# A change to a kernel

A Trainium2 kernel in raw Bass. Each change is traced through the code before it is run; then its result is given, and at the end why.

## The inputs

From the reference program:

~~~python
kernel_name = 'mk_adj_preln_d2_adj_r2_0a3ae3'
_drawn_inputs = setup_inputs
def setup_inputs(seed: int=0):
    np.random.seed(seed)
    _w = jnp.asarray
    def _rec_inputs():
        import jax
        import jax.numpy as jnp
        _gk = jax.random.key(seed)
        x = -9.806e-05 + 1 * jax.random.normal(jax.random.fold_in(_gk, 1), (4096, 64), jnp.float32)
        _a = jax.random.bernoulli(jax.random.fold_in(_gk, 2), 0.000976562, (4096, 4096))
        _a = jnp.logical_or(_a, jnp.swapaxes(_a, -1, -2))
        _a = jnp.logical_or(_a, jnp.eye(4096, dtype=bool))
        adj = _a.astype(jnp.int32)
        return (x, adj)
    x, adj = _rec_inputs()
    def _L0_gnn_setup():
        import jax, jax.numpy as jnp
        import numpy as np
        ALPHA = 0.2
        NEG_BIG = -9000000000000000.0
        key = jax.random.key(seed)
        k1, k2, k3, k4, k5 = jax.random.split(key, 5)
        N, M, F_in, F_out = (4096, 4096, 64, 64)
        item_embs = jax.random.normal(k1, (N, F_in), dtype=jnp.float32)
        entity_embs = jax.random.normal(k2, (M, F_in), dtype=jnp.float32)
        adj = jax.random.randint(k3, (N, M), 0, 2, dtype=jnp.int32)
        W = jax.random.normal(k4, (F_in, F_out), dtype=jnp.float32)
        a = jax.random.normal(k5, (2 * F_out, 1), dtype=jnp.float32)
        return {'item_embs': item_embs, 'entity_embs': entity_embs, 'adj': adj, 'W': W, 'a': a}
    _L0_gnn_all = _L0_gnn_setup()
    _L0_gnn_in = {k: v for k, v in _L0_gnn_all.items() if k in ('entity_embs', 'W', 'a')}
    del _L0_gnn_all
    def _L1_gnn_setup():
        import jax, jax.numpy as jnp
        import numpy as np
        N = 8192
        D = 64
        key = jax.random.key(seed)
        kx, ka = jax.random.split(key)
        x = jax.random.normal(kx, (N, D), dtype=jnp.float32)
        adj = jax.random.randint(ka, (N, N), 0, 2, dtype=jnp.int32)
        return {'x': x, 'adj': adj}
    _L1_gnn_all = _L1_gnn_setup()
    _L1_gnn_in = {k: v for k, v in _L1_gnn_all.items() if k in ()}
    del _L1_gnn_all
    return {'x': x, 'adj': adj, 'L0_gnn_entity_embs': _L0_gnn_in['entity_embs'], 'L0_gnn_W': _L0_gnn_in['W'], 'L0_gnn_a': _L0_gnn_in['a']}
def setup_inputs(seed=0):
    import zlib
    import numpy as np
    out = dict(_drawn_inputs(seed))
    spreads = {}
    factors = {}
    for name, (base, spread) in spreads.items():
        noise = np.random.default_rng([zlib.crc32(name.encode()), seed]).standard_normal(out[name].shape)
        drawn = base * np.exp(spread * noise) if base else spread * noise
        out[name] = jnp.asarray(drawn.astype(out[name].dtype))
    for name, factor in factors.items():
        out[name] = (out[name] * factor).astype(out[name].dtype)
    return out
~~~

## The kernel

This version passes the check below. Parts that the changes do not touch are left out, as marked.

~~~python
from contextlib import ExitStack
import concourse.bass as bass
from concourse import mybir
P = 128
F32 = mybir.dt.float32
BF16 = mybir.dt.bfloat16
FP8 = mybir.dt.float8e4
I32 = mybir.dt.int32
U16 = mybir.dt.uint16
ALU = mybir.AluOpType
ACT = mybir.ActivationFunctionType
X = mybir.AxisListType.X
ALPHA = 0.2
# ... lines 14 to 20 stand in the diff
KC = 32
STEPS = 18
SHIFT = 13
# ... lines 24 to 45 stand in the diff
    NP = NH // 2
    NT = M // P
    IT = N // P
    NQ = NT // 4
    first = [sum(HALVES[:b]) for b in range(NB + 1)]
    chunk0 = [f * NQ for f in first]
    NC = chunk0[NB]
    STEPS_ALL = NB * NT
    def width(b):
        return HALVES[b] * HALF
    def tile_at(b, jt):
        return COLUMNS[b][jt // SUB] * SUB + jt % SUB
    def place(b, j):
        return COLUMNS[b].index(j)
    def tiles(b):
        return 4 // HALVES[b]
    def block_of(q):
        return max(b for b in range(NB) if chunk0[b] <= q)
    def step_of(p):
        b = block_of(p)
        return b * NT + (p - chunk0[b]) * tiles(b)
# ... lines 67 to 87 stand in the diff
        def sb(name, shape, dt):
            return ctx.enter_context(nc.sbuf_tensor(name, shape, dt))
        def ps(name, shape, dt=F32):
            return ctx.enter_context(nc.psum_tensor(name, shape, dt))
        def sem(name):
            return ctx.enter_context(nc.semaphore(name))
        am = sb("am", [P, RING, CHUNK], BF16)
        edge = sb("edge", [P, EDGES, 2 * CHUNK], FP8)
        part = sb("part", [P, len(VISITS), HALF], F32)
        yp = sb("yp", [P, YS, 2 * HALF], F32)
# ... lines 98 to 100 left out
        xs = sb("xs", [P, NP, HALF], F32)
        h0 = sb("h0", [P, NP, HALF], F32)
        enta = sb("enta", [P, NT, D + 1], F32)
        h3 = sb("h3", [P, IT, 3 * D], BF16)
        gtab = sb("gtab", [P, NT, KC], BF16)
        num = sb("num", [P, HALF], F32)
        ta = sb("ta", [P, HALF], F32)
        tm = sb("tm", [P, HALF], F32)
        rs = sb("rs", [P, HALF], F32)
        rows = sb("rows", [P, HALF], F32)
        mats = sb("mats", [P, 4, P], F32)
        eyeb = sb("eyeb", [P, P], BF16)
        onesf = sb("onesf", [P, P], F32)
        onesb = sb("onesb", [P, P], BF16)
        w8 = sb("w8", [P, P], F32)
        w8s = sb("w8s", [P, 2], F32)
# ... lines 117 to 120 left out
        wt_sb = sb("wt_sb", [D, 2 * D], F32)
        a_sb = sb("a_sb", [D, 2], F32)
        wrow = sb("wrow", [P, D], F32)
        tcol = sb("tcol", [P, NT], F32)
        t8neg = sb("t8neg", [P, NT], F32)
        tbias = sb("tbias", [P, NT], F32)
        kq = sb("kq", [P, 4, NT], F32)
        pw = sb("pw", [P, NT], I32)
# ... lines 129 to 132 left out
        s8c = sb("s8c", [P, IT], F32)
        esum = sb("esum", [P, 2, D + 1], F32)
        esp = sb("esp", [P, 2, D + 1], BF16)
        mhalf = sb("mhalf", [P, 2 * SUB], F32)
        rstd0 = sb("rstd0", [P, NP, 2 * SUB], F32)
# ... lines 138 to 147 left out
        inv = rows[D:P]
        lone = rows[0:3].bitcast(BF16)
        turn32 = gmax[D:P, 0:HALF]
        cols32 = turn32.rearrange("p (c k) -> p c k", k=32)[:, :, 0:1]
        prod = am[:, 18:22].rearrange("p c n -> p (c n)").bitcast(F32)[:, 0:NT * D].rearrange(
# ... lines 153 to 159 stand in the diff
        def edges(v):
            u = LOADED.index(v)
            if u < RINGED:
                flat = edge[:, u % EDGES]
            else:
                flat = am[:, ring_chunk(u) % RING].bitcast(FP8)
            return flat.rearrange("p (t i) -> p t i", t=4)
        def masks(v, i, s):
            if v in DIRECT:
                at = i % 2 * 2 * HALF + s * HALF
                return am[:, chunks_of(*ORDER[v])[i // 2] % RING, at:at + HALF]
            return edges(v)[:, i, s * HALF:(s + 1) * HALF]
        pa = ps("pa", [P, 4, HALF])
# ... lines 173 to 180 stand in the diff
        def bank_s(b, i):
            return (rowp, turned)[i]
        def bank_t(b, i):
            return (turned, rowp)[i]
        ld_w = sem("ld_w")
        ld_eye = sem("ld_eye")
        ld_ent = sem("ld_ent")
        ld_x = sem("ld_x")
        landed = [sem(f"landed{k}") for k in range(RING)]
# ... lines 190 to 196 stand in the diff
        arep_ready = sem("arep_ready")
        wrow_ps = sem("wrow_ps")
# ... lines 199 to 205 left out
        gtab_ready = sem("gtab_ready")
        tb_ready = sem("tb_ready")
        esum_ps = sem("esum_ps")
        esum_sb = sem("esum_sb")
# ... lines 210 to 217 left out
        h0_ready = sem("h0_ready")
        s8c_ps = sem("s8c_ps")
        s_col = sem("s_col")
# ... lines 221 to 233 left out
        pv_done = sem("pv_done")
        den_sb = sem("den_sb")
        num_sb = sem("num_sb")
# ... lines 237 to 253 left out
        h_ready = sem("h_ready")
# ... lines 255 to 258 left out
        def unit_of(j):
            return max(b for b in range(NB) if first[b] <= j) + 1
        def lanes(b):
            return slice(first[b] % 2 * D, first[b] % 2 * D + HALVES[b] * D)
        def pair(b):
            return first[b] // 2
        def natural(b):
            at = slice(first[b] * SUB, first[b + 1] * SUB)
# ... lines 267 to 276 stand in the diff
            for p in range(NP):
                sp.wait_ge(out_ready, p + 1)
                sp.dma_start(out[p], yp[:, p, 0:HALF]).then_inc(out_done, 16)
            sp.wait_ge(out_done, 16 * NP)
        @block.gpsimd
        def _(pool):
            g = nc.gpsimd
            steps = [0]
            def link(ins):
                steps[0] += 1
                ins.then_inc(pool_chain, 1)
                pool.wait_ge(pool_chain, steps[0])
            def load(q):
                if q == 18:
                    pool.wait_ge(m2_ready, 1)
                if q == 22:
                    pool.wait_ge(wrow_ps, 1)
                if q >= RING:
                    pool.wait_ge(y_made, step_past(q - RING))
# ... lines 296 to 315 stand in the diff
                link(g.iota(wk[k * KC:(k + 1) * KC], [[0, 1]], base=1, channel_multiplier=1,
                            allow_small_or_imprecise_dtypes=True))
            g.tensor_scalar(wk[:], wk[:], float(STEPS), 0.0, ALU.mult, ALU.add).then_inc(consts, 1)
            g.memset(onesf[:], 1.0).then_inc(consts, 1)
# ... lines 320 to 328 stand in the diff
            pool.wait_ge(w1_sb, 1)
            g.tensor_tensor(w8[:], onesf[:], w1c[:].to_broadcast([P, P]), ALU.mult).then_inc(w8_ready, 1)
            pool.wait_ge(ld_eye, 16)
            link(g.tensor_tensor(w8s[:], w1c[:].to_broadcast([P, 2]), mean2, ALU.mult))
            g.tensor_scalar(w8s[:], w8s[:], float(D), 0.0, ALU.mult, ALU.add).then_inc(w8_ready, 1)
            def spread_out(p):
                pool.wait_ge(var0_sb, p + 1)
                link(g.tensor_scalar(rstd0[:, p], rstd0[:, p], 1.0, EPS, ALU.mult, ALU.add))
                link(g.tensor_tensor(rstd0[:, p], rstd0[:, p], mhalf[:], ALU.pow))
                g.tensor_tensor(yp[:, p].rearrange("p (t k) -> p t k", k=P),
                                eyef.unsqueeze(1).to_broadcast([P, 2 * SUB, P]),
                                rstd0[:, p].unsqueeze(2).to_broadcast([P, 2 * SUB, P]), ALU.mult).then_inc(sd_ready, 1)
            for q in range(4, 8):
                load(q)
            for p in range(NP):
# ... lines 344 to 349 stand in the diff
            w = 2 * (D + 1)
            link(g.tensor_tensor(ta[:, 0:w], ta[:, 0:w], ta[:, w:2 * w], ALU.add))
            link(g.tensor_tensor(esum[:, 0], ta[:, 0:D + 1], ta[:, D + 1:w], ALU.add))
            link(g.tensor_copy(esp[:, 0], esum[:, 0]))
            link(g.tensor_tensor(esum[:, 0], esum[:, 0], esp[:, 0], ALU.subtract))
            link(third(0, esp[:, 1]))
            link(g.tensor_copy(esp[:, 0], esum[:, 0]))
            link(g.tensor_tensor(esum[:, 0], esum[:, 0], esp[:, 0], ALU.subtract))
            link(third(1, esum[:, 1]))
            link(g.tensor_tensor(esp[:, 1], esp[:, 1], esum[:, 1], ALU.add))
            link(g.tensor_copy(esp[:, 0], esum[:, 0]))
            link(third(2, esum[:, 1]))
            g.tensor_tensor(esp[:, 1], esp[:, 1], esum[:, 1], ALU.add).then_inc(esp_ready, 1)
            def deviations(b):
                pool.wait_ge(var_sb, b + 1)
                link(g.tensor_scalar(rstd[:], rstd[:], 1.0, EPS, ALU.mult, ALU.add))
                g.tensor_tensor(rstd[:], rstd[:], mhalf[:], ALU.pow).then_inc(rstd_ready, 1)
            def own(w):
# ... lines 368 to 383 stand in the diff
                    load_edges(u)
                    u += 1
                if b >= 1 and jt == FIN[b - 1]["vs"] + 1:
# ... lines 387 to 392 left out
            deviations(NB - 1)
            for w in OWN[6:]:
                own(w)
# ... lines 396 to 403 stand in the diff
            act.wait_ge(ld_eye, 16)
            sc.copy(eyeb[:], eyef).then_inc(eyeb_ready, 1)
            def s_rows(b, h):
                i = h - first[b]
                act.wait_ge(srow_ps, h + 1)
                if b >= 2 and i == 0:
                    act.wait_ge(y_made, (b - 1) * NT)
                sc.copy(s8b[:, b % 2, i * HALF:(i + 1) * HALF], bank_s(b, i)).then_inc(s8_ready, 1)
            def v_rows(b, h):
                i = h - first[b]
                act.wait_ge(vrow_ps, h + 1)
                if b >= 2 and i == 0:
                    act.wait_ge(am_ready, chunk0[b - 1])
                    act.wait_ge(lone_ready, b - 1)
                sc.copy(vx[:, b % 2, i * HALF:(i + 1) * HALF], bank_s(b, i)).then_inc(vx_ready, 1)
            def sums_out(b):
                act.wait_ge(pv_done, (b + 1) * NT)
# ... lines 421 to 434 stand in the diff
                act.wait_ge(neg_ready, b + 1)
                sc.activation(tm[:], tm[:], ACT.Exp, scale=-1.0).then_inc(expm_ready, 1)
            def squares(b):
                act.wait_ge(xc_ps, b + 1)
                sc.activation(tm[:], turned, ACT.Square).then_inc(sq_ready, 1)
                sc.activation(ta[:], turned, ACT.Relu).then_inc(relu_ready, 1)
            def variances(b):
# ... lines 442 to 444 left out
                sc.copy(rstd[:], rowp[:, 0:2 * SUB]).then_inc(var_sb, 1)
            def highs(b):
                hh, at = natural(b)
                act.wait_ge(hh_ready, b + 1)
                sc.copy(h3[:, at, 0:D], hh).then_inc(hi_ready, 1)
            def middles(b):
                hh, at = natural(b)
                act.wait_ge(rest_ready, b + 1)
                sc.copy(h3[:, at, D:2 * D], hh).then_inc(mid_ready, 1)
            def move_out(k):
                act.wait_ge(piece_done, VISITS[k] + 1)
                sc.copy(part[:, k], pb[:, 3]).then_inc(part_ready, 1)
            for p in range(NP):
                act.wait_ge(x0_ps, p + 1)
                sc.activation(yp[:, p, 0:HALF], pb[:, p], ACT.Square).then_inc(x0_sq, 1)
                sc.activation(h0[:, p], pb[:, p], ACT.Relu).then_inc(x0_relu, 1)
                act.wait_ge(var0_ps, p + 1)
# ... lines 462 to 476 stand in the diff
                act.wait_ge(y_made, n + 1)
# ... lines 478 to 486 stand in the diff
                        sums_out(b - 1)
                    if jt == f["e"]:
                        negatives(b - 1)
                    if jt == f["sq"]:
                        squares(b - 1)
                    if jt == f["vs"]:
                        variances(b - 1)
                    if jt == f["hi"]:
                        highs(b - 1)
                    if jt == f["mid"]:
                        middles(b - 1)
                for k, v in enumerate(VISITS):
                    if n == PIECE_AT[v] + 5:
                        move_out(k)
                if b + 1 < NB:
                    for i, h in enumerate(range(first[b + 1], first[b + 2])):
                        if jt == SROWS[b][i] + 1:
                            s_rows(b + 1, h)
                        if jt == VROWS[b] + 1:
                            v_rows(b + 1, h)
            sums_out(NB - 1)
            negatives(NB - 1)
            squares(NB - 1)
            variances(NB - 1)
            highs(NB - 1)
            middles(NB - 1)
        @block.vector
        def _(dve):
            v = nc.vector
            steps = [0]
            def link(ins):
                steps[0] += 1
                ins.then_inc(dve_chain, 1)
                dve.wait_ge(dve_chain, steps[0])
            def normed(p):
                dve.wait_ge(rstd0_ps, p + 1)
                dve.wait_ge(x0_relu, p + 1)
                v.tensor_tensor(h0[:, p], h0[:, p], pb[:, p], ALU.mult).then_inc(h0_ready, 1)
            dve.wait_ge(ld_w, 32)
            v.tensor_copy(arep, a_sb[:, 1:2].to_broadcast([D, P])).then_inc(arep_ready, 1)
# ... lines 527 to 548 left out
            link(v.tensor_scalar(kq[:, 0], kq[:, 1], ROUND, None, ALU.add))
            link(v.tensor_scalar(kq[:, 1], kq[:, 0], ROUND, None, ALU.subtract))
            v.tensor_scalar(pw[:], kq[:, 1], SHIFT * 2.0 ** 23, BASE * 2.0 ** 23, ALU.mult, ALU.add)
            dve.wait_ge(consts, 6)
            link(v.tensor_tensor(gtab[:], krow[:].unsqueeze(1).to_broadcast([P, NT, KC]),
                                 kq[:, 2].unsqueeze(2).to_broadcast([P, NT, KC]), ALU.is_equal))
            v.tensor_tensor(gtab[:], gtab[:], pw[:].bitcast(F32).unsqueeze(2).to_broadcast([P, NT, KC]),
                            ALU.mult).then_inc(gtab_ready, 1)
# ... lines 557 to 560 left out
            link(v.tensor_scalar(lim[:, 9:10], lim[:, 8:9], FLOOR, None, ALU.add))
            v.tensor_scalar(tbias[:], tcol[:], lim[:, 9:10], None, ALU.add).then_inc(tb_ready, 1)
            def read_sums(b):
                W = width(b)
                sums = pa[:, 0:HALVES[b]].rearrange("p k i -> p (k i)").bitcast(I32)
                dve.wait_ge(g_done, (b + 1) * NQ)
                if b >= 1:
                    dve.wait_ge(gt_ps, first[b])
                link(v.tensor_scalar(gmax[:, 0:W], sums, wk[:], None, ALU.min))
                v.scalar_tensor_tensor(out=gmax[:, 0:W], in0=sums, scalar=2.0 ** -23 / SHIFT, in1=gmax[:, 0:W],
                                       op0=ALU.mult, op1=ALU.add).then_inc(gmax_ready, 1)
            def largest(b, h):
                i = h - first[b]
                dve.wait_ge(gt_ps, h + 1)
                v.tensor_reduce(um[:, i * SUB:(i + 1) * SUB], bank_t(b, i).rearrange("p (c k) -> p c k", k=P),
                                X, ALU.max).then_inc(um_ready, 1)
# ... lines 577 to 583 stand in the diff
                link(v.scalar_tensor_tensor(out=vq[:, 2, 0:s], in0=vq[:, 0, 0:s], scalar=ALPHA, in1=vq[:, 1, 0:s],
                                            op0=ALU.mult, op1=ALU.max))
                link(v.tensor_scalar(vb[:, 0, 0:s], vq[:, 2, 0:s], -1.0, lim[:, 9:10], ALU.mult, ALU.subtract))
                link(v.scalar_tensor_tensor(out=vb[:, 1, 0:s], in0=vq[:, 3, 0:s], scalar=-8.0, in1=vb[:, 0, 0:s],
                                            op0=ALU.add, op1=ALU.max))
                link(v.tensor_tensor(vb[:, 2, 0:s].bitcast(U16), vb[:, 1, 0:s].bitcast(U16),
                                     unit[:, 0:s].bitcast(U16), ALU.bitwise_xor))
                if b >= 1:
                    dve.wait_ge(vrow_ps, first[b])
                v.tensor_tensor(vd[:, 0:s], eyeb[:].unsqueeze(1).to_broadcast([P, s, P]),
                                vb[:, 2, 0:s].unsqueeze(2).to_broadcast([P, s, P]), ALU.mult).then_inc(vd_ready, 1)
            def put_shift(b, c):
                q = chunk0[b] + c
                if c == 0:
                    dve.wait_ge(vx_ready, first[b + 1])
                for w in DIRECT:
                    if q in chunks_of(*ORDER[w]):
                        dve.wait_ge(piece_done, w + 1)
                at = am[:, q % RING].bitcast(U16).rearrange("p (t i) -> p t i", t=tiles(b))
                v.tensor_tensor(at, at, vx[:, b % 2, 0:width(b)].bitcast(U16).unsqueeze(1).to_broadcast(
                    [P, tiles(b), width(b)]), ALU.bitwise_xor).then_inc(am_ready, 1)
            def lone_rows(b):
# ... lines 606 to 617 stand in the diff
            def weighted(b):
                dve.wait_ge(inv_ps, b + 1)
                dve.wait_ge(num_sb, first[b + 1])
                if b >= 1:
                    dve.wait_ge(hn_ps, b)
                link(v.tensor_tensor(ta[:], num[:], turned, ALU.mult))
                v.tensor_tensor(ta[:], ta[:], h0[:, pair(b)], ALU.add).then_inc(a_ready, 1)
            def rows_on(b):
                p, r = pair(b), lanes(b)
                dve.wait_ge(expm_ready, b + 1)
                link(v.scalar_tensor_tensor(out=ta[:], in0=ta[:], scalar=0.0, in1=tm[:], op0=ALU.max, op1=ALU.add))
                v.tensor_tensor(xs[r, p], ta[r], xs[r, p], ALU.add).then_inc(c_ready, 1)
            def normed_again(b):
                m = HALVES[b]
                s = first[b] % 2
                dve.wait_ge(hn_ps, b + 1)
                dve.wait_ge(rstd_ready, b + 1)
                hh, at = natural(b)
                v.tensor_tensor(hh.rearrange("p (s c) d -> p c s d", s=m),
                                turned.rearrange("p (c s d) -> p c s d", c=SUB, d=D)[:, :, s:s + m],
                                rstd[:].rearrange("p (c s) -> p c s", s=2)[:, :, s:s + m].unsqueeze(3).to_broadcast(
                                    [P, SUB, m, D]), ALU.mult).then_inc(hh_ready, 1)
            def rests(b):
                hh, at = natural(b)
                dve.wait_ge(hi_ready, b + 1)
                v.tensor_tensor(hh, hh, h3[:, at, 0:D], ALU.subtract).then_inc(rest_ready, 1)
            def lasts(b):
                hh, at = natural(b)
                dve.wait_ge(mid_ready, b + 1)
                v.tensor_tensor(h3[:, at, 2 * D:3 * D], hh, h3[:, at, D:2 * D], ALU.subtract).then_inc(h_ready, 1)
            def add_part(k):
                p = ORDER[VISITS[k]][0]
# ... lines 650 to 663 stand in the diff
                b, jt = n // NT, n % NT
                W = width(b)
                T = tiles(b)
                c = jt // T
                if jt == 0:
                    dve.wait_ge(s8_ready, first[b + 1])
                if jt % T == 0:
                    dve.wait_ge(am_ready, chunk0[b] + c + 1)
                if n >= YS:
                    dve.wait_ge(pv_done, n - YS + 1)
                at = tile_at(b, jt)
                v.scalar_tensor_tensor(out=yp[:, n % YS, 0:W], in0=s8b[:, b % 2, 0:W], scalar=t8neg[:, at:at + 1],
                                       in1=am[:, (chunk0[b] + c) % RING, jt % T * W:(jt % T + 1) * W],
                                       op0=ALU.max, op1=ALU.add).then_inc(y_made, 1)
                if jt % T == T // 2 - 1 and c + 1 < HALVES[b] * NQ:
                    put_shift(b, c + 1)
                if b >= 1:
                    f = FIN[b - 1]
                    if jt == f["inv"]:
# ... lines 683 to 713 left out
            for p in range(NP):
                dve.wait_ge(piece_done, 26 + 2 * p)
                v.scalar_tensor_tensor(out=yp[:, p, 0:HALF], in0=gather(24 + 2 * p), scalar=-1.0, in1=xs[:, p],
                                       op0=ALU.add, op1=ALU.add).then_inc(out_ready, 1)
        @block.tensor
        def _(pe):
            t = nc.tensor
            pe.wait_ge(arep_ready, 1)
            t.matmul(turned[:, 0:D], arep, wt_sb[:, 0:D], start=True, stop=True)
            t.matmul(turned[:, D:D + 1], wt_sb[:], a_sb[:, 0:1], start=True, stop=True).then_inc(wrow_ps, 1)
            def variance(p):
# ... lines 725 to 727 left out
                for c in range(SUB):
                    at = (p * SUB + c) * 2
                    mm = t.matmul(rowp[:, at:at + 2], yp[:, p, c * P:(c + 1) * P], mean2, start=True, stop=True)
                mm.then_inc(var0_ps, 1)
            def deviation(p):
                pe.wait_ge(sd_ready, p + 1)
                pe.wait_ge(x0_relu, p + 1)
                for s in range(2):
                    mm = t.matmul(pb[s * D:(s + 1) * D, p], onesf[:, 0:D], yp[:, p, s * HALF:(s + 1) * HALF],
                                  start=True, stop=True, tile_position=(0, s * D))
                mm.then_inc(rstd0_ps, 1)
            def s_rows(b, h):
                i = h - first[b]
                pe.wait_ge(h0_ready, h // 2 + 1)
# ... lines 742 to 747 stand in the diff
                if b >= 2:
                    if i == 0:
                        pe.wait_ge(var_sb, b - 1)
                    else:
# ... lines 752 to 762 stand in the diff
                for q in range(chunk0[b] + k * m, chunk0[b] + (k + 1) * m):
# ... lines 764 to 771 stand in the diff
                        at = jt % T * W + i * HALF
                        mm = t.matmul(pa[g * KC:(g + 1) * KC, i], gtab[:, tile_at(b, jt)],
                                      am[:, (chunk0[b] + jt // T) % RING, at:at + HALF],
                                      start=(k == 0), stop=(k == NQ - 1), tile_position=(0, g * KC))
                mm.then_inc(g_done, 1)
            def turn(b, h):
                i = h - first[b]
                pe.wait_ge(gmax_ready, b + 1)
                pe.wait_ge(s8_ready, first[b + 1])
                if b >= 1:
                    pe.wait_ge(um_ready, first[b])
                for c in range(SUB):
                    mm = t.transpose(bank_t(b, i)[:, c * P:(c + 1) * P],
                                     gmax[:, i * HALF + c * P:i * HALF + (c + 1) * P], eyef)
                mm.then_inc(gt_ps, 1)
            def v_rows(b, h):
                i = h - first[b]
                pe.wait_ge(vd_ready, b + 1)
                pe.wait_ge(um_ready, first[b + 1])
                t.matmul(bank_s(b, i), onesb[:], vd[:, i * SUB:(i + 1) * SUB].rearrange("p c k -> p (c k)"),
                         start=True, stop=True).then_inc(vrow_ps, 1)
            def lone_rows(b, h):
# ... lines 794 to 800 stand in the diff
                    pe.wait_ge(vx_ready, first[b + 2])
                else:
                    pe.wait_ge(hh_ready, b)
                t.matmul(turned, pick[D:P], inv, start=True, stop=True).then_inc(inv_ps, 1)
            def centred(b):
                pe.wait_ge(c_ready, b + 1)
                t.matmul(turned, centre, xs[:, pair(b)], start=True, stop=True).then_inc(xc_ps, 1)
            def variance_again(b):
                pe.wait_ge(sq_ready, b + 1)
                pe.wait_ge(relu_ready, b + 1)
                for c in range(SUB):
                    mm = t.matmul(rowp[:, 2 * c:2 * c + 2], tm[:, c * P:(c + 1) * P], mean2, start=True, stop=True)
                mm.then_inc(var_ps, 1)
                for c in range(SUB):
                    mm = t.transpose(turned[:, c * P:(c + 1) * P], ta[:, c * P:(c + 1) * P], eyef)
                mm.then_inc(hn_ps, 1)
            def neighbours(v, i):
                p, j = ORDER[v]
                jt = j * SUB + i
                if i == 0:
                    if v in DIRECT:
# ... lines 822 to 839 stand in the diff
                                      masks(v, i, s),
                                      start=(v in OPENS and i == 0 and k == 0),
                                      stop=((v in VISITS or j == NH - 1) and i == SUB - 1 and k == 2),
                                      tile_position=(0, s * D))
                if i == SUB - 1:
                    mm.then_inc(piece_done, 1)
            pe.wait_ge(ld_eye, 16)
            pe.wait_ge(ld_x, 16)
            for p in range(NP):
                t.matmul(pb[:, p], centre, xs[:, p], start=True, stop=True).then_inc(x0_ps, 1)
# ... lines 850 to 853 left out
            t.transpose(turned[0:2, 2 * P:3 * P], m2[:, 0:2], eyef).then_inc(m2t_ps, 1)
            pe.wait_ge(d2_ready, 1)
            pe.wait_ge(consts, 6)
# ... lines 857 to 887 stand in the diff
                    for k in range(NQ):
                        if sum_at(b2, k) == n:
                            biggest(b2, k)
                if b >= 1:
                    f = FIN[b - 1]
                    if jt == f["bc"]:
                        spread(b - 1)
                    if jt == f["xc"]:
                        centred(b - 1)
                    if jt == f["var"]:
                        variance_again(b - 1)
                if b + 1 < NB:
                    for i, h in enumerate(range(first[b + 1], first[b + 2])):
                        if jt == SROWS[b][i]:
                            s_rows(b + 1, h)
                        if jt == TURN[b]:
                            turn(b + 1, h)
# ... lines 905 to 923 stand in the diff
            pieces(range(0, 6))
            spread(NB - 1)
            pieces(range(6, 13))
            centred(NB - 1)
            pieces(range(13, 15))
            variance_again(NB - 1)
            pieces(range(15, (len(ORDER) - PIECES) * SUB))
def kernel(x, adj, L0_gnn_entity_embs, L0_gnn_W, L0_gnn_a):
# ... lines 932 to 934 left out
    N, D = x.shape
    M = adj.shape[1]
    NT, NP = M // P, N // HALF // 2
    parts = []
    r = 0
    for m, order in zip(HALVES, COLUMNS):
        t = 4 // m
        a = np.asarray(adj)[r:r + m * HALF].reshape(m * HALF, M // HALF, HALF)[:, list(order)]
        a = a.reshape(m * HALF, NT // t, t, P).transpose(1, 3, 2, 0)
        parts.append(a.reshape(NT // t, P, CHUNK))
        r += m * HALF
    e = np.ascontiguousarray(np.asarray(L0_gnn_entity_embs).reshape(NT, P, D).transpose(1, 0, 2))
# ... lines 947 to 969 left out
~~~

## The check

Each version is built for the chip and then run in the instruction-level simulator with its race detector on. The run must end, and the outputs must be finite and agree with the reference within bounds. A version can fail by a data race, a semaphore race, a deadlock, NaN or inf, wrong values, a read of memory that it has not written, or a refusal by the build. The simulator fills memory that was never written with NaN and refuses most reads of bytes that still belong to an earlier tile.

## Change 1, to the kernel above

~~~diff
--- before.py
+++ after.py
@@ -14,7 +14,7 @@
 EPS = 1e-5
 HALF = 512
 SUB = HALF // P
-HALVES = (1, 1, 2, 2, 2)
+HALVES = (2, 2, 2, 2)
 CHUNK = 2048
 RING = 23
 YS = 4
@@ -24,22 +24,21 @@
 BASE = 6
 ROUND = 1.5 * 2.0 ** 23
 FLOOR = 16.0
-COLUMNS = ((0, 1, 2, 3, 4, 5, 6, 7), (0, 1, 2, 3, 4, 5, 6, 7), (2, 3, 4, 5, 6, 7, 0, 1),
-           (4, 5, 6, 7, 0, 1, 2, 3), (6, 7, 0, 1, 2, 3, 4, 5))
+COLUMNS = ((0, 1, 2, 3, 4, 5, 6, 7), (2, 3, 4, 5, 6, 7, 0, 1), (4, 5, 6, 7, 0, 1, 2, 3), (6, 7, 0, 1, 2, 3, 4, 5))
 ORDER = ((1, 0), (1, 1), (0, 0), (0, 1), (2, 0), (2, 1), (2, 2), (2, 3), (3, 0), (3, 1), (3, 2), (3, 3),
          (0, 2), (0, 3), (3, 4), (3, 5), (1, 2), (1, 3),
          (0, 4), (0, 5), (1, 4), (1, 5), (2, 4), (2, 5),
          (0, 6), (0, 7), (1, 6), (1, 7), (2, 6), (2, 7), (3, 6), (3, 7))
-PIECE_AT = (70, 80, 85, 89, 96, 100, 111, 115, 120, 124, 128, 132, 136, 140, 144, 148, 152, 156)
+PIECE_AT = (47, 51, 57, 61, 67, 71, 79, 83, 89, 93, 97, 101, 105, 109, 113, 117, 121, 125)
 PIECES = len(PIECE_AT)
 DIRECT = (0, 1, 4, 5, 6, 7, 8, 9, 10, 11, 14, 15)
 LOADED = tuple(v for v in range(len(ORDER)) if v not in DIRECT)
 VISITS = (1, 3, 7)
 OPENS = (0, 2, 4, 8, 12, 16, 22)
-PART_AT = (118, 122, 154)
+PART_AT = (91, 95, 123)
 EDGES = 4
 RINGED = 6
-LOAD_AT = (48, 54, 62, 70, 94, 98)
+LOAD_AT = (28, 34, 56, 62, 70, 74)
 def graph_layers(nc, adj_t, xt, ent, w_t, a_cols, eye, out, N, M, D):
     NB = len(HALVES)
     NH = N // HALF
@@ -67,21 +66,20 @@
     def step_past(p):
         return step_of(p) + tiles(block_of(p))
     def landed_at(q):
-        n = max(0, int((q - 8) * 2.2) - 3) if q < 32 else 0
+        n = max(0, int((q - 16) * 1.2)) if q < 32 else 0
         return max(n, step_past(q - RING) + 5) if q >= RING else n
     def sum_at(b, k):
         n = landed_at(chunk0[b] + (k + 1) * HALVES[b] - 1) + 1
         return max(n, read_at(b - 1) + 2) if b >= 2 else n
     def read_at(b):
         return sum_at(b, NQ - 1) + 1
-    SROWS = [(8,), (14, 18), (13, 15), (13, 15)]
-    TURN = [max(read_at(b + 1) - b * NT + d, SROWS[b][-1] + 3) for b, d in ((0, 2), (1, 2), (2, 1), (3, 1))]
+    SROWS = [(8, 10), (13, 15), (13, 15)]
+    TURN = [max(read_at(b + 1) - b * NT + 1, SROWS[b][-1] + 3) for b in range(NB - 1)]
     LARGEST = [t + 2 for t in TURN]
     SHIFTS = [t + 3 for t in TURN]
-    VROWS = [SHIFTS[0] + 2, SHIFTS[1] + 1, SHIFTS[2] + 1, SHIFTS[3] + 1]
-    FIN = [dict(den=1, inv=2, bc=3, t=5, e=6, c=8, xc=9, sq=10, var=11, vs=12, h=15, hi=16, r=18, mid=19, lo=21)]
-    FIN += [dict(den=1, inv=2, bc=3, t=4, e=4, c=6, xc=7, sq=7, var=8, vs=9, h=11, hi=11, r=12, mid=12, lo=14)
-            ] * (NB - 2)
+    VROWS = [t + 1 for t in SHIFTS]
+    FIN = [dict(den=1, inv=2, bc=3, t=4, e=4, c=6, xc=7, sq=7, var=8, vs=9, h=11, hi=11, r=12, mid=12, lo=14)
+           ] * (NB - 1)
     LONE_AT = 6
     ctx = ExitStack()
     with ctx:
@@ -153,7 +151,7 @@
             "p (t d) -> p t d", d=D)
         arep = am[0:D, 22].bitcast(F32)[:, 0:P]
         def chunks_of(p, j):
-            q = chunk0[p + 1] + 2 * place(p + 1, j)
+            q = chunk0[p] + 2 * place(p, j)
             return q, q + 1
         def ring_chunk(u):
             return NC - RING + u - RINGED
@@ -173,8 +171,9 @@
         pb = ps("pb", [P, 4, HALF])
         turned = pa[:, 2]
         rowp = pa[:, 3]
-        def acc(h):
-            return pb[:, h % 3]
+        def acc2(b):
+            return pb[:, (2, 1)[b % 2]]
+        dens = pb[:, 0]
         def gather(v):
             p = ORDER[v][0]
             return pb[:, 3] if v <= VISITS[-1] else (pa[:, 0], pa[:, 1], pb[:, 2], pb[:, 3])[p]
@@ -190,7 +189,6 @@
         edges_in = {v: sem(f"edges_in{v}") for v in LOADED}
         out_done = sem("out_done")
         consts = sem("consts")
-        zeroed = sem("zeroed")
         eyeb_ready = sem("eyeb_ready")
         dve_chain = sem("dve_chain")
         pool_chain = sem("pool_chain")
@@ -267,10 +265,12 @@
             return rs[:, 0:HALVES[b] * SUB * D].rearrange("p (t d) -> p t d", d=D), at
         OWN = [v for v, (p, j) in enumerate(ORDER) if j // 2 == p]
         def own_at(v):
-            return PIECE_AT[v] - 2
+            return PIECE_AT[v] - 3
         block = ctx.enter_context(nc.Block())
         @block.sync
         def _(sp):
+            sp.dma_start(wt_sb[:], w_t).then_inc(ld_w, 16)
+            sp.dma_start(a_sb[:], a_cols).then_inc(ld_w, 16)
             sp.dma_start(enta[:], ent).then_inc(ld_ent, 16)
             sp.dma_start(mats[:], eye).then_inc(ld_eye, 16)
             sp.dma_start(xs[:], xt).then_inc(ld_x, 16)
@@ -296,20 +296,13 @@
                 pool.dma_start(am[:, q % RING], adj_t[q]).then_inc(landed[q % RING], 16)
             def load_edges(u):
                 v = LOADED[u]
-                p, j = ORDER[v]
                 if u >= RINGED:
                     pool.wait_ge(y_made, step_past(ring_chunk(u)))
                 elif u >= EDGES:
                     pool.wait_ge(piece_done, LOADED[u - EDGES] + 1)
-                if p == 0:
-                    for h in range(2):
-                        pool.dma_start(edges(v)[:, :, h * HALF:(h + 1) * HALF],
-                                       adj_t[chunk0[h] + j].rearrange("p (t i) -> p t i", t=4)
-                                       ).then_inc(edges_in[v], 16)
-                else:
-                    q = chunks_of(p, j)[0]
-                    pool.dma_start(edges(v).rearrange("p (c t) i -> p c (t i)", c=2),
-                                   adj_t[q:q + 2].rearrange("c p n -> p c n")).then_inc(edges_in[v], 16)
+                q = chunks_of(*ORDER[v])[0]
+                pool.dma_start(edges(v).rearrange("p (c t) i -> p c (t i)", c=2),
+                               adj_t[q:q + 2].rearrange("c p n -> p c n")).then_inc(edges_in[v], 16)
             g.iota(krow[:], [[1, KC]], base=0, channel_multiplier=0,
                    allow_small_or_imprecise_dtypes=True).then_inc(consts, 1)
             for k in range(P // KC):
@@ -320,9 +313,6 @@
             g.memset(onesb[:], 1.0).then_inc(consts, 1)
             g.memset(unit[:], 1.0).then_inc(consts, 1)
             g.memset(mhalf[:], -0.5).then_inc(consts, 1)
-            link(g.memset(rows[:], 0.0))
-            link(g.memset(rows[D + 32:D + 33], 1.0))
-            g.memset(num[:], 0.0).then_inc(zeroed, 1)
             pool.wait_ge(consts, 6)
             for q in range(4):
                 load(q)
@@ -344,6 +334,8 @@
                 spread_out(p)
                 for q in range(8 + 2 * p, 10 + 2 * p):
                     load(q)
+            for q in range(16, RING):
+                load(q)
             pool.wait_ge(esum_sb, 1)
             def third(k, dst):
                 return g.tensor_tensor(dst, esp[:, 0], eyef[:, k:k + 1].to_broadcast([P, D + 1]), ALU.mult)
@@ -368,16 +360,16 @@
                 p, j = ORDER[w]
                 at = j % 2 * HALF
                 pool.wait_ge(eyeb_ready, 1)
-                pool.wait_ge(edges_in[w], 32 if p == 0 else 16)
+                pool.wait_ge(edges_in[w], 16)
                 for i in range(SUB):
                     e = edges(w)[:, i, at + i * P:at + (i + 1) * P]
                     g.tensor_tensor(e, e, eyeb[:], ALU.add, saturate=False).then_inc(own_ready, 1)
             def edges_at(u):
                 return step_past(ring_chunk(u)) if u >= RINGED else LOAD_AT[u]
-            q, u = 16, 0
+            q, u = RING, 0
             for n in range(STEPS_ALL):
                 b, jt = n // NT, n % NT
-                while q < NC and (q < RING or step_past(q - RING) <= n):
+                while q < NC and step_past(q - RING) <= n:
                     load(q)
                     q += 1
                 while u < len(LOADED) and edges_at(u) <= n:
@@ -396,8 +388,6 @@
         @block.scalar
         def _(act):
             sc = nc.scalar
-            act.dma_start(wt_sb[:], w_t).then_inc(ld_w, 16)
-            act.dma_start(a_sb[:], a_cols).then_inc(ld_w, 16)
             act.wait_ge(wrow_ps, 1)
             sc.copy(wrow[:], turned[:, 0:D]).then_inc(wrow_sb, 1)
             sc.activation(w1c[:], turned[:, D:D + 1], ACT.Copy, scale=1 - ALPHA).then_inc(w1_sb, 1)
@@ -421,14 +411,10 @@
                 if b >= 1:
                     act.wait_ge(inv_ps, b)
                     act.wait_ge(a_ready, b)
-                else:
-                    act.wait_ge(zeroed, 1)
-                for h in range(first[b], first[b + 1]):
-                    s = h % 2
-                    sc.copy(rows[D + s * 32:D + s * 32 + 1], acc(h)[D:D + 1, :]).then_inc(den_sb, 1)
-                for h in range(first[b], first[b + 1]):
-                    s = h % 2
-                    sc.copy(num[s * D:(s + 1) * D], acc(h)[0:D, :]).then_inc(num_sb, 1)
+                    act.wait_ge(h_ready, b)
+                sc.copy(inv, dens[D:P, :]).then_inc(den_sb, 1)
+                sc.copy(rs[D:P], dens[0:D, :]).then_inc(den_sb, 1)
+                sc.copy(num[:], acc2(b)).then_inc(num_sb, 2)
             def negatives(b):
                 act.wait_ge(a_ready, b + 1)
                 sc.activation(tm[:], ta[:], ACT.Relu, scale=-1.0).then_inc(neg_ready, 1)
@@ -462,15 +448,17 @@
                 sc.copy(rstd0[:, p].rearrange("p (s c) -> p c s", s=2),
                         rowp[:, p * 2 * SUB:(p + 1) * 2 * SUB].rearrange("p (c s) -> p c s", s=2)
                         ).then_inc(var0_sb, 1)
-            def s_cols(pairs, src):
-                sc.copy(s8c[:, pairs.start * 2 * SUB:pairs.stop * 2 * SUB].rearrange("p (u s c) -> p u c s", s=2, c=SUB),
-                        src.rearrange("p (u c s) -> p u c s", c=SUB, s=2)).then_inc(s_col, 1)
+            def s_cols():
+                act.wait_ge(s8c_ps, 1)
+                sc.copy(s8c[:].rearrange("p (u s c) -> p u c s", s=2, c=SUB),
+                        pb[:, 3, 0:IT].rearrange("p (u c s) -> p u c s", c=SUB, s=2)).then_inc(s_col, 1)
             act.wait_ge(esum_ps, 1)
-            sc.copy(ta[:, 0:4 * (D + 1)], pa[:, 1, 0:4 * (D + 1)]).then_inc(esum_sb, 1)
+            sc.copy(ta[:, 0:4 * (D + 1)], turned[:, 0:4 * (D + 1)]).then_inc(esum_sb, 1)
             s_rows(0, 0)
-            act.wait_ge(s8c_ps, 1)
-            s_cols(slice(0, 1), pb[:, 0, 0:2 * SUB])
+            s_rows(0, 1)
+            s_cols()
             v_rows(0, 0)
+            v_rows(0, 1)
             act.wait_ge(tb_ready, 1)
             for n in range(STEPS_ALL):
                 b, jt = n // NT, n % NT
@@ -478,9 +466,6 @@
                 y = yp[:, n % YS, 0:width(b)]
                 at = tile_at(b, jt)
                 sc.activation(y, y, ACT.Exp, bias=tbias[:, at:at + 1]).then_inc(exp_done, 1)
-                if n == 3:
-                    act.wait_ge(s8c_ps, 2)
-                    s_cols(slice(1, NP), pb[:, 3, 0:(NP - 1) * 2 * SUB])
                 if b >= 1:
                     f = FIN[b - 1]
                     if jt == f["den"]:
@@ -577,7 +562,7 @@
             def shifts(b):
                 s = HALVES[b] * SUB
                 dve.wait_ge(um_ready, first[b + 1])
-                dve.wait_ge(s_col, 1 if b <= 1 else 2)
+                dve.wait_ge(s_col, 1)
                 v.tensor_scalar(vq[:, 3, 0:s], um[:, 0:s], STEPS / 2.0, -3e38, ALU.is_ge, ALU.mult)
                 link(v.tensor_scalar(vq[:, 0, 0:s], um[:, 0:s], lim[:, 5:6], lim[:, 7:8], ALU.mult, ALU.add))
                 link(v.tensor_tensor(vq[:, 1, 0:s], vq[:, 0, 0:s], s8c[:, first[b] * SUB:first[b + 1] * SUB], ALU.add))
@@ -606,12 +591,11 @@
                 dve.wait_ge(vx_ready, first[b + 1])
                 if b >= 1:
                     dve.wait_ge(pv_done, (b - 1) * NT + LONE_AT + 2)
-                else:
-                    dve.wait_ge(zeroed, 1)
                 v.tensor_scalar(lone[:, 0:width(b)], vx[0:3, b % 2, 0:width(b)], -2.0 ** 126 * (1 - 2.0 ** -9), None,
                                 ALU.is_le).then_inc(lone_ready, 1)
             def inverses(b):
                 dve.wait_ge(den_sb, first[b + 1])
+                link(v.tensor_tensor(inv, inv, rs[D:P], ALU.add))
                 link(v.transpose(turn32, inv))
                 link(v.reciprocal(cols32, cols32))
                 v.transpose(inv, turn32).then_inc(inv_sb, 1)
@@ -650,14 +634,13 @@
                 dve.wait_ge(part_ready, k + 1)
                 dve.wait_ge(xc_ps, unit_of(2 * p + 1))
                 return v.tensor_tensor(xs[:, p], xs[:, p], part[:, k], ALU.add)
-            normed(0)
-            normed(1)
-            normed(2)
+            for p in range(NP):
+                normed(p)
             dve.wait_ge(eyeb_ready, 1)
             read_sums(0)
             largest(0, 0)
+            largest(0, 1)
             shifts(0)
-            normed(3)
             put_shift(0, 0)
             lone_rows(0)
             for n in range(STEPS_ALL):
@@ -742,6 +725,7 @@
                 pe.wait_ge(w8_ready, 2)
                 if b == 0:
                     pe.wait_ge(var0_sb, NP)
+                    pe.wait_ge(esum_sb, 1)
                 if b >= 1:
                     pe.wait_ge(vx_ready, first[b])
                     pe.wait_ge(s8_ready, first[b])
@@ -752,11 +736,12 @@
                         pe.wait_ge(hh_ready, b - 1)
                 s = h % 2 * D
                 t.matmul(bank_s(b, i), w8[s:s + D], h0[s:s + D, h // 2], start=True, stop=True).then_inc(srow_ps, 1)
-            def s_cols(pairs, dst):
-                for k, p in enumerate(pairs):
+            def s_cols():
+                pe.wait_ge(h0_ready, NP)
+                for p in range(NP):
                     for c in range(SUB):
-                        at = (k * SUB + c) * 2
-                        mm = t.matmul(dst[:, at:at + 2], h0[:, p, c * P:(c + 1) * P], w8s[:], start=True, stop=True)
+                        at = (p * SUB + c) * 2
+                        mm = t.matmul(pb[:, 3, at:at + 2], h0[:, p, c * P:(c + 1) * P], w8s[:], start=True, stop=True)
                 mm.then_inc(s8c_ps, 1)
             def biggest(b, k):
                 m, T, W = HALVES[b], tiles(b), width(b)
@@ -764,8 +749,6 @@
                     pe.wait_ge(landed[q % RING], 16 * (q // RING + 1))
                 if b >= 1 and k == 0:
                     pe.wait_ge(gmax_ready, b)
-                if b == 2 and k == 0:
-                    pe.wait_ge(esum_sb, 1)
                 for i in range(m):
                     for g in range(4):
                         jt = 4 * k + g
@@ -794,7 +777,11 @@
                 i = h - first[b]
                 pe.wait_ge(esp_ready, 1)
                 pe.wait_ge(lone_ready, b + 1)
-                t.matmul(acc(h)[0:D + 1, :], esp[0:3, 1], lone[:, i * HALF:(i + 1) * HALF], start=False, stop=False)
+                r = lone[:, i * HALF:(i + 1) * HALF]
+                t.matmul(acc2(b)[i * D:(i + 1) * D, :], esp[0:3, 1, 0:D], r, start=False, stop=False,
+                         tile_position=(0, i * D))
+                t.matmul(dens[i * 32:i * 32 + 1, :], esp[0:3, 1, D:D + 1], r, start=False, stop=False,
+                         tile_position=(0, i * 32))
             def spread(b):
                 pe.wait_ge(inv_sb, b + 1)
                 if b + 1 < NB:
@@ -822,18 +809,18 @@
                         for q in chunks_of(p, j):
                             pe.wait_ge(landed[q % RING], 16 * (q // RING + 1))
                     else:
-                        pe.wait_ge(edges_in[v], 32 if p == 0 else 16)
+                        pe.wait_ge(edges_in[v], 16)
                     pe.wait_ge(h_ready, unit_of(j))
                     if v in OWN:
                         pe.wait_ge(own_ready, (OWN.index(v) + 1) * SUB)
                     if v == 0:
-                        pe.wait_ge(s_col, 2)
+                        pe.wait_ge(s_col, 1)
                     elif v - 1 in VISITS:
                         pe.wait_ge(part_ready, VISITS.index(v - 1) + 1)
                     if v == 12:
                         pe.wait_ge(gmax_ready, NB)
                     if v == 22:
-                        pe.wait_ge(num_sb, first[NB - 2] + 2)
+                        pe.wait_ge(num_sb, first[NB - 1])
                 for k in range(3):
                     for s in range(2):
                         mm = t.matmul(gather(v)[s * D:(s + 1) * D, :], h3[:, jt, k * D:(k + 1) * D],
@@ -857,31 +844,30 @@
             t.matmul(turned[:, 3 * P:3 * P + 2], onesf[0:2, :], d2[:], start=True, stop=True).then_inc(lim_ps, 1)
             for p in range(1, NP):
                 variance(p)
+            deviation(0)
+            deviation(1)
+            pe.wait_ge(gtab_ready, 1)
             pe.wait_ge(ld_ent, 16)
             w = 4 * (D + 1)
             for k in range(NT // 4):
-                mm = t.matmul(pa[:, 1, 0:w], onesf[:], enta[:, 4 * k:4 * k + 4].rearrange("p t d -> p (t d)"),
+                mm = t.matmul(turned[:, 0:w], onesf[:], enta[:, 4 * k:4 * k + 4].rearrange("p t d -> p (t d)"),
                               start=(k == 0), stop=(k == NT // 4 - 1))
             mm.then_inc(esum_ps, 1)
-            deviation(0)
-            pe.wait_ge(gtab_ready, 1)
-            for k in range(3):
+            biggest(0, 0)
+            deviation(2)
+            biggest(0, 1)
+            deviation(3)
+            biggest(0, 2)
+            s_rows(0, 0)
+            s_rows(0, 1)
+            biggest(0, 3)
+            s_cols()
+            for k in range(4, NQ):
                 biggest(0, k)
-            deviation(1)
-            s_rows(0, 0)
-            pe.wait_ge(h0_ready, 1)
-            s_cols((0,), pb[:, 0])
-            biggest(0, 3)
-            biggest(0, 4)
-            deviation(2)
-            biggest(0, 5)
-            biggest(0, 6)
-            deviation(3)
-            biggest(0, 7)
-            turn(0, 0)
-            v_rows(0, 0)
-            pe.wait_ge(h0_ready, NP)
-            s_cols(range(1, NP), pb[:, 3])
+            for h in range(2):
+                turn(0, h)
+            for h in range(2):
+                v_rows(0, h)
             for n in range(STEPS_ALL):
                 b, jt = n // NT, n % NT
                 for b2 in range(1, NB):
@@ -905,19 +891,28 @@
                         if jt == VROWS[b]:
                             v_rows(b + 1, h)
                 pe.wait_ge(exp_done, n + 1)
-                for h in range(first[b], first[b + 1]):
-                    i = h - first[b]
-                    if jt == 0 and h >= 3:
-                        pe.wait_ge(num_sb, h - 2)
-                    mm = t.matmul(acc(h)[0:D + 1, :], enta[:, tile_at(b, jt)], yp[:, n % YS, i * HALF:(i + 1) * HALF],
-                                  start=(jt == 0), stop=(jt == NT - 1))
-                mm.then_inc(pv_done, 1)
+                if jt == 0 and b >= 2:
+                    pe.wait_ge(num_sb, first[b - 1])
+                for s in range(2):
+                    t.matmul(acc2(b)[s * D:(s + 1) * D, :], enta[:, tile_at(b, jt), 0:D],
+                             yp[:, n % YS, s * HALF:(s + 1) * HALF],
+                             start=(jt == 0), stop=(jt == NT - 1), tile_position=(0, s * D))
+                for v, at in enumerate(PIECE_AT):
+                    if at <= n < at + SUB:
+                        neighbours(v, n - at)
+                if jt % 2 == 1:
+                    if jt == 1 and b >= 1:
+                        pe.wait_ge(den_sb, first[b])
+                    for r in range(2):
+                        for s in range(2):
+                            at = r * D + s * 32
+                            mm = t.matmul(dens[at:at + 32, :], onesf[:, 0:32],
+                                          yp[:, (n - 1 + r) % YS, s * HALF:(s + 1) * HALF],
+                                          start=(jt == 1), stop=(jt == NT - 1), tile_position=(0, at))
+                    mm.then_inc(pv_done, 2)
                 if jt == LONE_AT:
                     for h in range(first[b], first[b + 1]):
                         lone_rows(b, h)
-                for v, at in enumerate(PIECE_AT):
-                    if at <= n < at + SUB:
-                        neighbours(v, n - at)
             def pieces(tiles_of):
                 for k in tiles_of:
                     neighbours(PIECES + k // SUB, k % SUB)
~~~

### Trace

1. Hunks in order.
- Constants: `HALVES = (2, 2, 2, 2)`, four COLUMNS, new `PIECE_AT`, `PART_AT`, `LOAD_AT`.
- Schedule: `landed_at`, `SROWS`, `TURN`, `VROWS`, `FIN`.
- `chunks_of` takes unit p, not p+1.
- PSUM: `acc2(b)` is pb bank 2 or 1, `dens` is pb bank 0.
- `zeroed`, its memsets and its waits go. `own_at` is one step earlier. The weight DMAs move to SP.
- `load_edges` keeps only the two-chunk form, with 16 increments. Loads 16..22 move before the `esum_sb` wait.
- `sums_out` copies dens into `inv` and `rs[D:P]`, and acc2 into num.
- A single `s_cols` uses pb bank 3. esum moves from pa bank 1 to `turned`.
- `inverses` gains an add. `normed` is looped. The PE prologue is reordered.
- The main PE loop uses column tiles and `pv_done` += 2.

2. Sizes. first=[0,2,4,6,8], chunk0=[0,16,32,48,64], NC=64, STEPS_ALL=128. Unit b covers pair b, `lanes(b)` is 0:128, and each chunk holds T=2 tiles of W=1024. The host packs 2*HALF rows into 16 chunks per unit, which agrees. `chunks_of(1,0)` = 16+2*6 = 28,29.

3. Is `pv_done` safe in jumps of two? DVE at n waits for `n - YS + 1`. At n=4 it needs 1, and gets 2 after PE step 1, whose dens matmuls read slots 0 and 1. At n=5 it needs 2. At n=126 it needs 123 and gets 124 after step 123. Every dens read of the reused slot precedes the increment. For these slots PE step n-3 needs `exp_done` n-2, which forms no cycle with DVE at n. `sums_out` waits for 32(b+1), an even value. Lone rows for unit b wait for (b-1)*32+8, reached at jt=7, after PE's lone matmuls at jt=6. Closed; PE matmuls complete in order by the Trainium skill's TensorE page.

4. Are the accumulations right? acc2 starts both column halves at jt=0. dens starts quadrants 0, 32, 64 and 96 at jt=1, with even y in 0:64 and odd y in 64:128. The Trainium skill's PSUM page clears bits per bank and per written quadrant, so starting one tile leaves the others alone. Lone rows at jt=6 add to acc2 halves and dens rows 0 and 32, after both starts. `onesf[:, 0:32]` is [128,32] and written under `consts` 6. Position (0,96) with 32 columns is the shape `biggest` already uses for KC=32.

5. Who frees the banks? Units 0..3 use pb banks 2,1,2,1. At b=2, jt=0, PE waits for `num_sb` >= 2, which unit 0's copy gives; at b=3, for 4. dens at jt=1 waits for `den_sb` >= 2b, met by both copies. ACT issues exp for jt=1 first, then `sums_out(b-1)`, which needs `pv_done` 32b and, from b=2 on, `inv_ps`, `a_ready` and `h_ready` of unit b-2, given in unit b-1's steps. No cycle. v=22 opens pb bank 2 after `num_sb` 6, so unit 2 is read; unit 3 is in bank 1.

6. Does dropping the zeroing expose unwritten memory? `sc.copy(inv, dens[D:P, :])` fills all 64 rows of inv, and the copy to `rs[D:P]` fills the other input. The num copy fills 128 rows. lone writes rows 0:3 over the full 1024 bf16. The add yields, at rows 64 and 96, dens 64+0 and 96+32: full denominators with lone terms. Reciprocal touches only column 0 of each transposed 32-block, hence those two rows. The other rows hold finite sums where zeros stood. `pick` has host contents that are not printed, but the old code also had rows there that must not contribute only if zero. Could nonzero rows matter? If pick named them, the result would change. The old memset at `rows[D + 32:D + 33]` and copies to D and D+32 show that selection is at those two rows; the pick data is left out, so this remains a small uncertainty.

7. Does writing rs destroy hh? hh of unit b-1 is read by highs, rests, middles and lasts; lasts increments `h_ready`. `act.wait_ge(h_ready, b)` covers it. Next, `normed_again(b)` on DVE follows the linked add that read rs. `inv` is covered by `inv_ps`, num by `a_ready`.

8. esum now shares `turned` with wrow, m2t and lim. m2t lies at columns 256:384, overlapping 256:260, but `d2_ready` passed. The lim value at 384:386 is read by DVE before kq and gtab, and PE waits for `gtab_ready` before esum. The DVE lines that read lim, and those just after gtab, are partly left out. The printed ones just after gtab use `lim[:, 8:9]` and `lim[:, 9:10]` from SBUF. Next, `s_rows(0,1)` writes turned after `esum_sb` 1, and `s_rows(0,0)` writes rowp after `var0_sb`. turn waits for `s8_ready` 2, and v_rows for `um_ready` 2. Closed as far as printed.

9. Prologue deadlock? Pool: loads 0..7, spread_out 0..3 with loads 8..15, then 16..22. q=18 waits for `m2_ready`, made by DVE before gtab; q=22 for `wrow_ps`. Neither waits for esp or esum from Pool in the printed code. PE deviations 2 and 3 come between biggest(0,0..2), which need chunks 0..5. DVE's normed(3) needs only deviation(3). s_cols on PE waits for `h0_ready` 4, so pb bank 3 has been read. ACT order esum, s_rows 0, s_rows 1, s_cols, v_rows matches PE order. biggest(0,7) needs chunk 15, loaded.

10. Schedule. read_at(1): landed_at(31)=max(18,23)=23, sum 24, read 25, TURN 26, VROWS 30, ACT copy at 31. read_at(2): 50+5=55, 56, 57, TURN 26. read_at(3)=89, TURN 26. sum_at(2,0)=28 and sum_at(3,0)=60, after reads 25 and 57. All fall inside their 32 steps.

11. Do DIRECT pieces read raw masks before the XOR? put_shift for c runs at jt=2(c-1). v0 (28,29) at 47..50, first XOR at 54. v1 (30,31) at 51..54, 58. v4 (40,41) 67..70, 78. v6 (44,45) 79..82, 86. v7 83..86, 90. v8 (52,53) 89..92, 102. v10 97..100, 110. v14 (60,61) 113..116, 118. v15 117..120, 122. The tightest is v14/v15: DVE at n=118 waits for `piece_done` 15, and PE step 116 needs only `exp_done` 117. No cycle.

12. Heads and parts. h of unit 0 is issued at 46, v0 at 47. Unit 1: 78, v6 at 79. Unit 2: 110, v14 at 113. move_out at 56, 66, 88 precedes openings at 57, 67, 89. add_part at 91, 95, 123 follows xc of its unit. v12 at 105 needs gmax 4, read at 89. v16 is on pa bank 1, same guard.

13. Edges: u=4 at 70 needs `piece_done` 3 (v2 ends at 60); u=5 at 74 needs 4 (v3 ends at 64). Ringed edges use chunks 41..54 after `y_made` of each, which follows its XOR and so its direct piece. The last chunks 55..63 stay untouched. own for v2 at 54 follows its load at 28. The placement of OWN[4:6] is left out.

14. Weighing. No printed line fails. The riskiest new access is esum in `turned`, closed by `pe.wait_ge(gtab_ready, 1)` before it and `pe.wait_ge(esum_sb, 1)` after it. The rs copy is closed by `act.wait_ge(h_ready, b)`. What remains is unseen host pick data and a few unseen DVE lines. The forecast is a pass.

Verdict before the run: it passes the check (chance of passing: 80 in 100).

### Result

The version deadlocked.

~~~text
DeadlockException: Deadlock detected!
simulate(): machine quiescent with 6 timeline(s) still parked — deadlock:
  Core 0: DVE is stuck at I-1469 (TensorScalarPtr, kernel.py:699): piece_done (Sem211) is 31 and must be >= 32. Everything found on this core that adds to it has run; PE I-3587 (Matmult, kernel.py:826) is the last in program order.
  Core 0: SP is stuck at I-64 (DMACopy, kernel.py:279): out_ready (Sem213) is 3 and must be >= 4. DVE I-1469 (TensorScalarPtr, kernel.py:699) would add 1, but DVE is stuck at it.
  Core 0: ACT is stuck at I-3594 (EventSemaphore, just after kernel.py:439): barrier_Pool_Activation_PE_DVE_SP_release (Sem97) is 0 and must be >= 1. PL I-3603 (EventSemaphore) would add 4, but comes 1 instruction after I-3602, where PL is stuck.
  Core 0: PE is stuck at I-3596 (EventSemaphore, just after kernel.py:826): barrier_Pool_Activation_PE_DVE_SP_release (Sem97) is 0 and must be >= 1. PL I-3603 (EventSemaphore) would add 4, but comes 1 instruction after I-3602, where PL is stuck.
  Core 0: PL is stuck at I-3602 (EventSemaphore, just after kernel.py:366): barrier_Pool_Activation_PE_DVE_SP_gather (Sem96) is 2 and must be >= 4. DVE I-3597 (Drain, just after kernel.py:699) would add 1, but comes 2 instructions after I-1469, where DVE is stuck; 1 more instruction would add to it.
~~~

## Trying a fix

The message shows DVE at its last output, with `piece_done` at 31 of the required 32, SP at `out_ready` 3 of 4, and the other engines at the closing barrier. `ORDER` has 32 pieces, each adding one only at `i == SUB - 1`. `HALVES` now gives 4 * 32 = 128 steps, so the last `n` is 127. The new `PIECE_AT` puts piece 17 at 125, needing 125..128. Tile `i` = 3 never runs, and `pieces` starts at piece 18. One count is lost, and that tile's contribution to pair 1 too. A repair must issue all four tiles once; with `pieces` still starting at piece 18, the start must be at most 124. Changing that entry suffices; lowering the output wait would leave the sum incomplete. Every other printed piece start fits.

~~~diff
--- before.py
+++ after.py
@@ -30,5 +30,5 @@
          (0, 4), (0, 5), (1, 4), (1, 5), (2, 4), (2, 5),
          (0, 6), (0, 7), (1, 6), (1, 7), (2, 6), (2, 7), (3, 6), (3, 7))
-PIECE_AT = (47, 51, 57, 61, 67, 71, 79, 83, 89, 93, 97, 101, 105, 109, 113, 117, 121, 125)
+PIECE_AT = (47, 51, 57, 61, 67, 71, 79, 83, 89, 93, 97, 101, 105, 109, 113, 117, 121, 124)
 PIECES = len(PIECE_AT)
 DIRECT = (0, 1, 4, 5, 6, 7, 8, 9, 10, 11, 14, 15)
~~~

Piece 17 then occupies 124..127 and supplies the missing count. At 124 the loop issues tile 3 of piece 16 before tile 0 of piece 17, so the bank's opening and the semaphore order hold. `own_at(17)` moves to 121, long after its edge load at 74. The doubled step adds no wait cycle. Left-out Pool placement and the host data behind `pick` could hide a value fault, but a pass is more likely. Chance of passing: 88 in 100.

The patched version passed the check.

The run confirms that a start at 124 supplies the missing count and that outputs agree; the patched version was not run on a chip. The patch cures the fault: the omitted tile runs, and no wait is added or loosened. It gives up one step of separation, since pieces 16 and 17 share step 124. Starting pieces 8 to 16 one step earlier as well would keep them apart. The pass also answers the forecast's worry over Pool placement and `pick`.

## Why change 1 failed

The rule comes from the code's own counts: a piece listed in `PIECE_AT` gets its four tiles only if its start plus `SUB` is at most `STEPS_ALL`, because the tail resumes at the next piece, not the next tile. Before the change the last piece just fitted: 156 + 4 = 160 = 5 × 32. A chip would hang too (not run): the Trainium skill's "Debugging Trainium Hangs" names unsatisfiable semaphore waits as a usual cause.

The trace in hindsight. Steps 11 to 13 never tested the end of the last piece. Step 1 listed the new `PIECE_AT` and step 2 gave `STEPS_ALL`=128, and step 11 listed the intervals of selected direct pieces only up to 117..120. Pieces 16 and 17 were not expanded, and the final waits were not visited.

Writing 125 + 4 = 129 beside 128 would have shown the missing tile, and so would totalling `piece_done` against `dve.wait_ge(piece_done, 26 + 2 * p)`.

Step 14's "No printed line fails" is false for that reason. The risks it ranked, `turned` and the `rs` copy, are not what stopped the run, and the patched version passed with both unchanged. Step 11's intervals and XOR steps recount correctly, as do step 10's schedule figures. Step 3 did carry its check of `pv_done` to n=126, one short of the last step; no such check near the end of the loop was made for `piece_done`.

To carry over. When a change shortens a step loop or rewrites a table of start steps, check that the last start plus its length does not exceed the step count, and that the pieces finished in the loop plus the pieces in the tail reach the largest value waited for.
